# A change to a kernel

A Trainium2 kernel in raw Bass. Each change is traced through the code before it is run; then its result is given, and at the end why.

## The inputs

From the reference program:

~~~python
kernel_name = 'mk_lm_tower_d1_tok_ids768_r4_5d4cfe'
~~~

The reference program's inputs, by name, type and shape:

~~~text
x: int32 [16, 128]
mask_BS_i1_0: int32 [16, 128]
pos_BS: int32 [16, 128]
L0_tok_word_emb: float32 [30522, 192]
L0_tok_pos_emb: float32 [128, 192]
L0_tok_type_emb: float32 [2, 192]
L0_tok_gamma: float32 [192]
L0_tok_beta: float32 [192]
L0_attn_in_proj_weight: float32 [576, 192]
L0_attn_in_proj_bias: float32 [576]
L0_attn_logit_scale: float32 [12, 1, 1]
L0_attn_head_scale: float32 [12, 1, 1]
L0_attn_out_w: float32 [192, 192]
L0_attn_out_b: float32 [192]
L0_ffn_Wqk: float32 [192, 384]
L0_ffn_bqk: float32 [384]
L0_ffn_Wv: float32 [3, 192, 64]
L0_ffn_bv: float32 [3, 64]
L0_ffn_conv_w: float32 [64, 1, 3]
L0_ffn_conv_b: float32 [64]
L0_ffn_glob: float32 [4, 64]
L0_ffn_pos_bias: float32 [64, 64]
L0_ffn_Wg1: float32 [192, 32]
L0_ffn_bg1: float32 [32]
L0_ffn_Wg2: float32 [32, 3]
L0_ffn_bg2: float32 [3]
L0_ffn_Wp: float32 [192, 192]
L0_ffn_bp: float32 [192]
~~~

## The kernel

This version passes the check below. Parts that the changes do not touch are left out, as marked.

~~~python
from contextlib import ExitStack
import concourse.bass as bass
from concourse import mybir
ALU = mybir.AluOpType
ACT = mybir.ActivationFunctionType
AX = mybir.AxisListType
F32 = mybir.dt.float32
F32R = mybir.dt.float32r
F16 = mybir.dt.float16
BF16 = mybir.dt.bfloat16
I32 = mybir.dt.int32
U32 = mybir.dt.uint32
P = 128
# ... lines 14 to 17 left out
def block_kernel(nc, word_ids, type_ids, pos_ids, word_emb, pos_emb, type_emb, gamma, beta,
# ... lines 19 to 21 left out
    C = word_emb.shape[1]
    T = word_ids.shape[1]
    H = logit_scale.shape[0]
    D = C // H
    L = out.shape[0]
    NPOS = P // L
    E = b_g2.shape[0]
    HD = C // E
    G1 = b_g1.shape[0]
    CB = C - P
    NG = 3
    J = H // 2
    U = L // 2
    NQKV = 3 * C
# ... lines 36 to 39 left out
    NW2 = 3 * C + G1
# ... lines 41 to 46 stand in the diff
            return ctx.enter_context(nc.sbuf_tensor(name, shape, dt))
        def pb(name, shape, dt=F32):
            return ctx.enter_context(nc.psum_tensor(name, shape, dt))
        def sem(name):
            return ctx.enter_context(nc.semaphore(name))
        def two(name, shape, dt=F32):
# ... lines 53 to 67 stand in the diff
        ident_h = sb("ident_h", [P, P], F16)
        ident_b = sb("ident_b", [P, P], BF16)
        minus_half = sb("minus_half", [P, 2 * H])
        keep_in = sb("keep_in", [P, 4 * P], F16)
        eps = sb("eps", [P, 3])
        own_pos = sb("own_pos", [P, NPOS], F16)
# ... lines 74 to 80 stand in the diff
        wo_f = sb("wo_f", [P, 2, C])
        wo_s = sb("wo_s", [P, 2, C])
# ... lines 83 to 89 left out
        conv_c = sb("conv_c", [HD, 4])
        wg2_b = sb("wg2_b", [P, E, G1])
# ... lines 92 to 100 stand in the diff
        rs1 = two("rs1", [P, 1])
        nrg = two("nrg", [P, C])
        st2 = two("st2", [P, 6])
        mv2 = two("mv2", [P, 2])
        ve2 = two("ve2", [P, 1])
        rs2 = two("rs2", [P, 1])
        xn = two("xn", [P, 2 * P])
        xt = two("xt", [P, 2, P])
        qkf = two("qkf", [P, 2 * C])
        sq = two("sq", [P, 2 * C])
# ... lines 111 to 119 left out
        rnk = two("rnk", [P, 2 * H])
        unit = two("unit", [P, 2 * C])
        qks = two("qks", [P, 2 * H, 4 * D], F16)
# ... lines 123 to 139 stand in the diff
        LAST = 6
        LO = LAST + 2
        s_ids = sem("ids_loaded")
        s_tabs = sem("tables_loaded")
        s_zero = sem("weights_zeroed")
        s_win = sem("w_in_loaded")
# ... lines 146 to 148 left out
        s_pc = sem("pool_constants")
        s_id = sem("identities_copied")
        s_own = sem("own_positions_built")
# ... lines 152 to 167 stand in the diff
        s_ln2 = sem("rstd2_done")
        s_xn = sem("xn_done")
        s_nd = sem("stats2_dve")
# ... lines 171 to 177 stand in the diff
        s_rn = sem("rnorm_done")
# ... lines 179 to 181 left out
        s_unit = sem("unit_done")
# ... lines 183 to 189 stand in the diff
        s_mx = sem("max_done")
# ... lines 191 to 194 left out
        s_pv = sem("pv_done")
# ... lines 196 to 202 left out
        s_h1 = sem("h1_done")
# ... lines 204 to 211 left out
        p_xl = two("p_xl", [P, 2, 2 * P], F32R)
# ... lines 213 to 219 stand in the diff
        g_lg = sb("g_lg", [P, L * E])
# ... lines 221 to 238 left out
        p_ri = two("p_ri", [P, 2 * E])
# ... lines 240 to 246 stand in the diff
        q_xT = sem("p_x_transposed")
# ... lines 248 to 251 left out
        q_qe = sem("p_qk_copied")
# ... lines 253 to 275 left out
        pQ = [psT, psS]
# ... lines 277 to 283 left out
        def wait(eng, s, value):
            if not isinstance(value, int) or value > 0:
                eng.wait_ge(s, value)
        def steps(eng, stages, n, last, enter=None):
            for s in range(n + last):
                if enter and s == last + 2:
                    enter()
                stages(s, s % 2, lambda off: 0 <= s - off < n)
# ... lines 292 to 296 left out
        pvt = psD[:, 0:NG * P]
        pvo = pvt.rearrange("p (h x) -> p h x", x=SLOT)
# ... lines 299 to 312 stand in the diff
            hs16 = head_scale.rearrange("h a b -> h (a b)")
            sp.dma_start(hs_col[:, 0:1], hs16[0:P // D, :].unsqueeze(1).broadcast_to([P // D, D, 1])).then_inc(s_wop, 16)
            sp.dma_start(hs_col[0:CB, 1:2], hs16[P // D:H, :].unsqueeze(1).broadcast_to([H - P // D, D, 1])).then_inc(s_wop, 16)
            sp.dma_start(wp_f[:, 0, :], w_p[0:P, :]).then_inc(s_wop, 16)
            sp.dma_start(wp_f[0:CB, 1, :], w_p[P:C, :]).then_inc(s_wop, 16)
# ... lines 318 to 321 left out
            for e in range(E):
                dst = slice(2 * C + e * HD, 2 * C + (e + 1) * HD)
# ... lines 324 to 343 left out
            steps(sp, stages2, U, 2)
            for b in range(2):
# ... lines 346 to 374 stand in the diff
                pool.affine_select(out=mm_own[:, p, :], in_=mm_own[:, p, :], compare_op=ALU.is_ge, fill=0.0,
                                   base=L * r0, pattern=[[1, P]], channel_multiplier=-L).then_inc(s_mm, 1)
                wait(pool, s_mm, 4 * p)
                pool.affine_select(out=mm_sel[:], in_=mm_sel[:], compare_op=ALU.not_equal, fill=1.0,
                                   base=-64 * p, pattern=[[-1, J], [0, P]], channel_multiplier=1).then_inc(s_mm, 1)
                pool.wait_ge(s_mm, 4 * p + 1)
                pool.affine_select(out=mm_own[:, p, :], in_=mm_own[:, p, :], compare_op=ALU.is_ge, fill=0.0,
                                   base=L - 1 - L * r0, pattern=[[-1, P]], channel_multiplier=L).then_inc(s_mm, 1)
                pool.wait_ge(s_mm, 4 * p + 3)
                pool.affine_select(out=mm_own[:, p, :], in_=mm_own[:, p, :], compare_op=ALU.not_equal, fill=MASK_K,
                                   base=-(r0 + NPOS), pattern=[[0, P]], channel_multiplier=1).then_inc(s_mm, 1)
            def causal_mask():
                pool.affine_select(out=causal[:], in_=causal[:], compare_op=ALU.is_ge, fill=CAUSAL_OFF, base=0,
                                   pattern=[[0, 2], [-1, P]], channel_multiplier=1).then_inc(s_cz, 1)
# ... lines 389 to 396 left out
            def rnorm(t, b):
# ... lines 398 to 409 left out
                pool.tensor_tensor(nwt_q[:], nwt_y[:], qk_scale[:], ALU.mult).then_inc(s_nw, 1)
                wait(pool, s_nw, 8 * t + 5)
                pool.tensor_tensor(nwt_v[:], nwt_u[:], nwt_y[:], ALU.mult).then_inc(s_nw, 1)
                wait(pool, s_nw, 8 * t + 7)
                pool.tensor_scalar(nwt_w[:], nwt_v[:], -0.5, 1.5, ALU.mult, ALU.add).then_inc(s_nw, 1)
# ... lines 415 to 430 stand in the diff
                if on(1):
                    wait(pool, s_nd, 2 * s)
# ... lines 433 to 442 stand in the diff
                if isinstance(s, int) and s < LO:
                    if s == 0:
                        mask_rows(0)
# ... lines 446 to 453 stand in the diff
                    pool.wait_ge(q_kz, 1)
            steps(pool, stages, T, LAST)
# ... lines 456 to 470 left out
                    gate(s - 2, b)
# ... lines 472 to 482 stand in the diff
                act.wait_ge(s_w2, 16 * 17)
                act.activation(w2_hi[:], w2_f[:], ACT.Copy).then_inc(s_w2h, 1)
# ... lines 485 to 499 stand in the diff
                if isinstance(t, int) and t == 0:
                    act.wait_ge(s_sb, 1)
                act.activation(seed[b][:], ssc[b][:].bitcast(I32), ACT.Exp, bias=seed_bias[:, 0:1], scale=-HALF_LN2 / BITS).then_inc(s_sd, 1)
# ... lines 503 to 535 left out
            def stages(s, b, on):
# ... lines 537 to 557 left out
                if on(4):
# ... lines 559 to 565 stand in the diff
                    late_setup()
            steps(act, stages, T, LAST)
# ... lines 568 to 571 left out
            def p_qkcopy(u, b):
# ... lines 573 to 577 left out
                k01 = pQ[b][:, 0, 2 * P:4 * P].rearrange("p (a n) -> p a n", a=2)
                k2 = pQ[b][HD:P, 1, 0:2 * P]
                f = float(HD) ** -0.5
# ... lines 581 to 587 stand in the diff
                    r = slice(HD * e, HD * (e + 1))
                    act.activation(k[r, 0:2, P * e:P * (e + 1)], k01[r, :, :], ACT.Copy, scale=f).then_inc(q_qe, 1)
                for a in range(2):
                    r = slice(HD * a, HD * (a + 1))
                    act.activation(q2[r, :], pQ[b][0:HD, 1, P * a:P * (a + 1)], ACT.Copy).then_inc(q_qe, 1)
# ... lines 593 to 644 left out
                    p_ytcopy(s - 1, 1 - b)
# ... lines 646 to 652 stand in the diff
            dve.memset(hs_col[:], 1.0).then_inc(s_zero, 1)
            dve.memset(eps[:, 0:2], 1e-5)
            dve.memset(eps[:, 2:3], 1e-12)
# ... lines 656 to 662 stand in the diff
                dve.memset(qks[b][:].rearrange("p h x -> p (h x)").bitcast(U32), 0)
                dve.memset(nmx[b][:].bitcast(U32), 0)
            dve.memset(mm_own[:], MASK_K).then_inc(s_zero, 1)
# ... lines 666 to 681 stand in the diff
                        dve.tensor_scalar(qks[b][:, h0_:h0_ + H, 3 * D:3 * D + NPOS],
                                          own_pos[:].unsqueeze(1).broadcast_to([P, H, NPOS]), f, None, ALU.mult).then_inc(s_qm, 1)
                    dve.memset(qks[b][:, 0:H, 3 * D + NPOS:3 * D + NPOS + 1], -MASK_Q).then_inc(s_qm, 1)
                    dve.memset(qks[b][:, H:2 * H, 3 * D + NPOS:3 * D + NPOS + 1], MASK_K).then_inc(s_qm, 1)
                    for p in range(2):
                        o = 64 * p + J
# ... lines 688 to 705 stand in the diff
                dve.memset(qk_scale[:, H:2 * H], KEY_SCALE).then_inc(s_qsc, 1)
            def mask_sums():
                dve.wait_ge(s_mm, 8)
                dve.tensor_tensor(mm_sum[:], mm_own[:, 0, :], mm_own[:, 1, :], ALU.add).then_inc(s_mm, 1)
                dve.wait_ge(s_mm, 9)
                dve.tensor_tensor(mm_lhs[:], mm_sel[:], mm_sum[:].unsqueeze(1).broadcast_to([P, J, P]), ALU.add).then_inc(s_mm, 1)
            def late_setup():
                dve.wait_ge(s_wop, 16 * 8)
                for c in range(2):
                    dve.tensor_scalar(wo_s[:, c, :], wo_f[:, c, :], hs_col[:, c:c + 1], None, ALU.mult).then_inc(s_ws, 1)
# ... lines 716 to 741 stand in the diff
                dve.scalar_tensor_tensor(h0[:, bass.ds(t, 1), :].rearrange("p a c -> p (a c)"), nrg[b][:], rs1[b][:, 0:1], beta_b[:],
                                         ALU.mult, ALU.add).then_inc(s_aff, 1)
            def stats2(t, b):
                wait(dve, s_aff, 2 * t + 2)
                wait(dve, s_ln2, 2 * t - 2)
                dve.bn_stats(st2[b][:], h0[:, bass.ds(t, 1), :].rearrange("p a c -> p (a c)")).then_inc(s_nd, 1)
                wait(dve, s_nd, 2 * t + 1)
                dve.bn_aggr(mv2[b][:], st2[b][:]).then_inc(s_nd, 1)
# ... lines 750 to 756 stand in the diff
                dve.tensor_reduce(ssq[b][:], sq[b][:].rearrange("p (h d) -> p h d", d=D), AX.X, ALU.add).then_inc(s_ss, 1)
# ... lines 758 to 764 left out
            def maxima(t, b, g):
                wait(dve, s_sc, 3 * t + g + 1)
                wait(dve, s_mT, t - 1)
                dst = nmx[b][:].rearrange("q (p x) -> q p x", p=2)[:, :, 2 * g:2 * g + 2]
                dve.tensor_reduce(dst, psS[:, :, 0:2 * P].rearrange("q p (j c) -> q p j c", j=2), AX.X, ALU.max,
                                  negate=True).then_inc(s_mx, 1)
            def attn_out(t, b):
# ... lines 772 to 775 left out
                dve.tensor_tensor(oa[b][:, 0:C].rearrange("p (h d) -> p h d", d=D), pvo[:, :, 0:D],
                                  rsum[b][:].unsqueeze(2).broadcast_to([P, H, D]), ALU.mult).then_inc(s_oa, 1)
            def residual(t, b):
# ... lines 779 to 816 stand in the diff
                    if s == 3:
                        mask_sums()
# ... lines 819 to 825 stand in the diff
            def p_stats_end(u, b):
                for a in range(2):
                    if isinstance(u, int):
                        wait(dve, q_st, 4 * u + 1 + a)
                    dve.bn_aggr(p_mv[b][:, a, :], p_st[b][:, a, :]).then_inc(q_st, 1)
            def p_norm(u, b):
                wait(dve, q_rs, 2 * u + 2)
                wait(dve, q_xT, u - 1)
                for a in range(2):
                    dve.tensor_scalar(p_xn[b][:, a, 0:C], hb[:, bass.ds(2 * u + a, 1), :].rearrange("p a c -> p (a c)"), p_mv[b][:, a, 0:1],
                                      p_rs[b][:, a:a + 1], ALU.subtract, ALU.mult).then_inc(q_xn, 1)
            def p_lo(u, b):
                wait(dve, q_hi, u + 1)
# ... lines 839 to 845 stand in the diff
                wait(dve, q_cv, 2 * u + 1)
                dve.scalar_tensor_tensor(c[:, :, 0:P - 1], q0[:, :, 1:P], conv_c[:, 2:3], c[:, :, 0:P - 1], ALU.mult, ALU.add).then_inc(q_cv, 1)
            def p_logits(u, b):
                wait(dve, q_gp, u + 1)
                dve.tensor_reduce(g_lg[:, bass.ds(2 * E * u, 2 * E)], p_rw[b][:].rearrange("p a e g -> p (a e) g"), AX.X, ALU.add).then_inc(q_lg, 1)
# ... lines 851 to 955 left out
# ... lines 956 to 995 stand in the diff
# ... lines 996 to 998 left out
                for i in range(4):
                    h0_ = (i // 2) * H + 4 * g + 2 * (i % 2)
                    m = pe.transpose(trb[:, i * P:(i + 1) * P], qks[b][:, h0_:h0_ + 2, :].rearrange("p h x -> p (h x)"), ident_h[:])
                m.then_inc(s_tr, 1)
# ... lines 1003 to 1008 stand in the diff
                        m = pe.matmul(psS[:, p, j * P:(j + 1) * P], qkt[b][r, g, j, :], qkt[b][r, g, 2 + j, :], start=True, stop=True)
                m.then_inc(s_sc, 1)
            def max_transpose(t, b):
                wait(pe, s_mx, 3 * t + 3)
# ... lines 1013 to 1025 left out
                m.then_inc(s_st, 1)
# ... lines 1027 to 1037 stand in the diff
                wait(pe, s_pvc, t + 1)
                for g in range(NG):
                    m = pe.transpose(pvt[:, g * P:(g + 1) * P], pvs[b][:, g * P:(g + 1) * P], ident[:])
                m.then_inc(s_bt, 1)
            def out_transpose(t, b):
                wait(pe, s_oa, t + 1)
                for c in range(2):
                    m = pe.transpose(psD[:, c * P:(c + 1) * P], oa[b][:, c * P:(c + 1) * P], ident[:])
# ... lines 1046 to 1108 stand in the diff
                    pe.wait_ge(s_h1, T)
# ... lines 1110 to 1204 left out
def kernel(**inputs):
# ... lines 1206 to 1212 left out
    def by_tile(ids):
        return ids.reshape(seqs, positions // near, near).transpose(1, 2, 0)
# ... lines 1215 to 1227 stand in the diff
    laid['b_qk'] = a['L0_ffn_bqk'][order]
    laid['w_g2'] = a['L0_ffn_Wg2'].T
    for name, key in (('w_v', 'Wv'), ('b_v', 'bv'), ('conv_w', 'conv_w'), ('conv_b', 'conv_b'), ('w_g1', 'Wg1'),
                      ('b_g1', 'bg1'), ('b_g2', 'bg2'), ('w_p', 'Wp'), ('b_p', 'bp')):
        laid[name] = a['L0_ffn_' + key]
# ... lines 1233 to 1243 left out
~~~

## The check

Each version is built for the chip and then run in the instruction-level simulator with its race detector on. The run must end, and the outputs must be finite and agree with the reference within bounds. A version can fail by a data race, a semaphore race, a deadlock, NaN or inf, wrong values, a read of memory that it has not written, or a refusal by the build. The simulator fills memory that was never written with NaN and refuses most reads of bytes that still belong to an earlier tile. The race detector takes semaphore waits and drains, with what follows from them, as order. Queue order serves between TensorE's matmuls and transposes, except in the row-tile case below; on another engine it does not order a compute instruction's write after an earlier compute instruction's read, whatever the distance. It also counts as data races, when nothing orders them, two engines on one PSUM bank and 32-partition quadrant, reads included; two matmuls from different row tiles of one tiling mode into one bank and quadrant; and two Pool instructions in which different Q7 cores both read or both write the same 16 partitions, the cores being counted from each operand's start partition. A wait on an engine's compute instruction covers its earlier compute instructions. Most reads of SBUF or PSUM bytes last written under another tensor's name are refused, padding included.

## Change 1, to the kernel above

~~~diff
--- before.py
+++ after.py
@@ -41,6 +41,8 @@
     DA = D + 1
     SLOT = 32
     HG = H // NG
+    QV = NQKV // 2
+    NV = 6
     ctx = ExitStack()
     with ctx:
         def sb(name, shape, dt=F32):
@@ -53,15 +55,14 @@
             return [sb(f"{name}{i}", shape, dt) for i in range(2)]
         ids_w = sb("ids_w", [P, T], I32)
         ids_t = sb("ids_t", [P, T], I32)
-        type_f = sb("type_f", [P, T])
-        pos_row_i = sb("pos_row_i", [P, T * P], I32)
-        iota_p = sb("iota_p", [P, 1])
+        ids_p = sb("ids_p", [P, T], I32)
+        ids_c = sb("ids_c", [P, T], I32)
+        pos_0 = sb("pos_0", [P, C])
+        type_0 = sb("type_0", [P, C])
         pos_tab = sb("pos_tab", [P, C])
         type_tab = sb("type_tab", [P, 2, C])
-        type_diff = sb("type_diff", [P, C])
-        pos_tab0 = sb("pos_tab0", [P, C])
-        pos_parts = sb("pos_parts", [P, 3, C], BF16)
-        pos_rest = sb("pos_rest", [P, 1, C])
+        pos_type = sb("pos_type", [P, 2, C])
+        pos_type_d = nc.dram_tensor("pos_type_d", (2 * P, C), F32, kind="Internal").ap()
         gamma_b = sb("gamma_b", [P, C])
         beta_b = sb("beta_b", [P, C])
         ident = sb("ident", [P, P])
@@ -74,7 +75,9 @@
         lscale = sb("lscale", [P, H])
         lscale_min = sb("lscale_min", [P, H])
         qk_scale = sb("qk_scale", [P, 2 * H])
-        wi_f = sb("wi_f", [P, 2, NQKV])
+        wi_f = sb("wi_f", [P, 2, QV])
+        wi_r = sb("wi_r", [P, QV])
+        wl_f = sb("wl_f", [P, 2, QV])
         w2_f = sb("w2_f", [P, 2, NW2])
         w2_hi = sb("w2_hi", [P, 2, NW2], F32R)
         w2_lo = sb("w2_lo", [P, 2, NW2], F32R)
@@ -92,9 +95,6 @@
         bg2_b = sb("bg2_b", [P, E])
         word = sb("word", [P, T, C])
         h0 = sb("h0", [P, T, C])
-        onehot = two("onehot", [P, P], BF16)
-        emb_a = two("emb_a", [P, C])
-        emb_b = two("emb_b", [P, C])
         st1 = two("st1", [P, 6])
         mv1 = two("mv1", [P, 2])
         ve1 = two("ve1", [P, 1])
@@ -123,17 +123,17 @@
         qkt = two("qkt", [P, NG, 4, P], F16)
         nmx = two("nmx", [P, P], F16)
         nmt = two("nmt", [P, P], F16)
-        vnew = two("vnew", [P, C])
-        vaug = two("vaug", [P, H, SLOT])
+        vaug = [sb(f"vaug{i}", [P, H, SLOT]) for i in range(NV)]
         et = two("et", [P, J, 2, P])
         pvs = two("pvs", [P, NG * P])
         rsum = two("rsum", [P, H])
         oa = two("oa", [P, 2 * P])
         ot = two("ot", [P, 2, P])
         h1t = two("h1t", [P, C])
-        psA = pb("psA", [P, 512])
+        psAC = pb("psAC", [P, 2, 512])
+        psA = psAC[:, 0, :]
+        psC = psAC[:, 1, :]
         psB = pb("psB", [P, 512])
-        psC = pb("psC", [P, 512])
         psD = pb("psD", [P, 512])
         psS = pb("psS", [P, 2, 512])
         psT = pb("psT", [P, 2, 512])
@@ -152,16 +152,19 @@
         s_qm = sem("mask_columns_built")
         s_qsc = sem("logit_scales")
         s_tb = sem("tables_added")
-        s_pp = sem("position_parts")
+        s_wc = sem("w_in_centred")
         s_one = sem("ones_columns")
         s_mm = sem("mask_rows_built")
         s_cz = sem("causal_built")
         s_ws = sem("w_out_scaled")
         s_w2h = sem("w2_high")
         s_w2l = sem("w2_low")
-        s_word = [sem(f"word_rows_{i}") for i in range(LO + 1)]
-        s_oh = sem("onehot_built")
-        s_pos = sem("pos_rows_out")
+        s_idx = sem("other_ids_loaded")
+        s_cix = sem("table_index")
+        s_ptd = sem("position_type_table_stored")
+        s_row0 = sem("first_tile_rows")
+        s_word = [sem(f"word_rows_{i}") for i in range(T)]
+        s_pt = [sem(f"position_type_rows_{i}") for i in range(T)]
         s_e1 = sem("embed_dve")
         s_ln1 = sem("rstd1_done")
         s_aff = sem("affine_done")
@@ -171,7 +174,6 @@
         s_qc = sem("qk_copied")
         s_xT = sem("x_transposed")
         s_xc = sem("x_t_copied")
-        s_qk = sem("qk_done")
         s_qkv = sem("qkv_done")
         s_sq = sem("squares_done")
         s_ss = sem("square_sums")
@@ -183,7 +185,6 @@
         s_uh = sem("unit_hi")
         s_ul = sem("unit_lo")
         s_v = sem("v_copied")
-        s_va = sem("v_augmented")
         s_tr = sem("qk_transposed")
         s_qkt = sem("qkt_copied")
         s_sc = sem("scores_done")
@@ -213,7 +214,7 @@
         q_all = sb("q_all", [P, U, 2 * P])
         q2_all = sb("q2_all", [P, U, P])
         k_bd = sb("k_bd", [P, U, 3, 2 * P])
-        q0_raw = [pos_row_i[0:HD, 2 * P * i:2 * P * (i + 1)].bitcast(F32) for i in range(2)]
+        q0_raw = two("q0_raw", [HD, 2 * P])
         v_all = word[:].rearrange("p t c -> p (t c)").rearrange("p (k d) -> p k d", d=HD)
         p_rl = two("p_rl", [P, 2, G1])
         p_rw = two("p_rw", [P, 2, E, G1])
@@ -240,7 +241,7 @@
         p_fc = two("p_fc", [P, 2 * E])
         p_sum = two("p_sum", [P, 2 * E])
         p_yt = two("p_yt", [P, 2, 2 * P])
-        p_o = [x[:].rearrange("p (a n) -> p a n", a=2) for x in qkf]
+        p_o = [x[:].rearrange("p (a n) -> p a n", a=2) for x in sq]
         q_st = sem("p_stats")
         q_rs = sem("p_rstd")
         q_xn = sem("p_xn_done")
@@ -299,14 +300,16 @@
         @block.sync
         def _(sp):
             sp.dma_start(ids_w[:], word_ids).then_inc(s_ids, 16)
-            sp.dma_start(pos_row_i[:], pos_ids.partition_broadcast(P)).then_inc(s_tabs, 16)
+            sp.dma_start(ids_p[:], pos_ids).then_inc(s_idx, 16)
             sp.dma_start(type_tab[:].rearrange("p a c -> p (a c)"),
                          type_emb.rearrange("a c -> (a c)").partition_broadcast(P)).then_inc(s_tabs, 16)
-            sp.dma_start(wi_f[:, 0, :], w_in[0:P, :]).then_inc(s_win, 16)
-            sp.wait_ge(s_zero, 1)
-            sp.dma_start(wi_f[0:CB, 1, :], w_in[P:C, :]).then_inc(s_win, 16)
-            sp.dma_start(wi_f[CB:CB + 1, 1, :], b_in.unsqueeze(0)).then_inc(s_win, 16)
-            sp.wait_ge(s_zero, 3)
+            sp.dma_start(wi_f[:].rearrange("p a n -> p (a n)"), w_in[0:P, :]).then_inc(s_win, 16)
+            for p in range(2):
+                half = slice(p * QV, (p + 1) * QV)
+                sp.dma_start(wi_r[p * CB:(p + 1) * CB - 1, :], w_in[P:C - 1, half]).then_inc(s_win, 16)
+                sp.dma_start(wi_r[(p + 1) * CB - 1:(p + 1) * CB, :], b_in[half].unsqueeze(0)).then_inc(s_win, 16)
+            sp.dma_start(wl_f[:].rearrange("p a n -> p (a n)"), w_in[C - 1, :].partition_broadcast(P)).then_inc(s_win, 16)
+            sp.wait_ge(s_zero, 2)
             sp.dma_start(wo_f[:, 0, :], w_out[0:P, :]).then_inc(s_wop, 16)
             sp.dma_start(wo_f[0:CB, 1, :], w_out[P:C, :]).then_inc(s_wop, 16)
             sp.dma_start(wo_f[CB:CB + 1, 1, :], b_out.unsqueeze(0)).then_inc(s_wop, 16)
@@ -346,29 +349,42 @@
                 sp.wait_ge(s_out[b], 16 * (U // 2))
         @block.gpsimd
         def _(pool):
-            pool.iota(iota_p[:], pattern=[[0, 1]], base=0, channel_multiplier=1,
-                      allow_small_or_imprecise_dtypes=True).then_inc(s_pc, 1)
             pool.memset(ident[:], 0.0).then_inc(s_pc, 1)
-            pool.wait_ge(s_pc, 2)
+            pool.wait_ge(s_pc, 1)
             pool.affine_select(out=ident[:], in_=ident[:], compare_op=ALU.not_equal, fill=1.0, base=0,
                                pattern=[[-1, P]], channel_multiplier=1).then_inc(s_pc, 1)
+            def rows_of(dst, table, ids, t, done):
+                pool.indirect_dma_start(dst, None, table, bass.IndirectOffsetOnAxis(ids[:, t:t + 1].bitcast(U32), 0)).then_inc(done, 16)
+            def gather(t):
+                rows_of(word[:, t, :], word_emb, ids_w, t, s_word[t])
+            def gather_pt(t):
+                if t == 1:
+                    pool.wait_ge(s_cix, 1)
+                    pool.wait_ge(s_ptd, 16)
+                pool.wait_ge(s_word[t], 16)
+                pool.indirect_dma_start(word[:, t, :], None, pos_type_d,
+                                        bass.IndirectOffsetOnAxis(ids_c[:, t:t + 1].bitcast(U32), 0),
+                                        compute_op=ALU.add).then_inc(s_pt[t], 16)
             pool.wait_ge(s_ids, 16)
-            def gather(t):
-                pool.indirect_dma_start(
-                    word[:, t, :], None, word_emb,
-                    bass.IndirectOffsetOnAxis(ids_w[:, t:t + 1].bitcast(U32), 0)).then_inc(s_word[min(t, LO)], 16)
-            for t in range(2):
+            gather(0)
+            pool.wait_ge(s_idx, 32)
+            rows_of(pos_0[:], pos_emb, ids_p, 0, s_pt[0])
+            rows_of(type_0[:], type_emb, ids_t, 0, s_pt[0])
+            for t in range(1, 3):
                 gather(t)
             pool.memset(own_pos[:], 1.0).then_inc(s_pc, 1)
-            pool.wait_ge(s_pc, 4)
+            pool.wait_ge(s_pc, 3)
             pool.affine_select(out=own_pos[:], in_=own_pos[:], compare_op=ALU.is_ge, fill=0.0, base=0,
                                pattern=[[-L, NPOS]], channel_multiplier=1).then_inc(s_pc, 1)
-            pool.wait_ge(s_pc, 5)
+            pool.wait_ge(s_pc, 4)
             pool.affine_select(out=own_pos[:], in_=own_pos[:], compare_op=ALU.is_ge, fill=0.0, base=L - 1,
                                pattern=[[L, NPOS]], channel_multiplier=-1).then_inc(s_own, 1)
-            for t in range(2, 8):
+            for t in range(3, 6):
                 gather(t)
-            LATER_WORDS = ((8,), (9, 10), (), (11, 12), (13,), (14,), (15,), ())
+            gather_pt(1)
+            gather_pt(2)
+            LATER_WORDS = ((6, 7), (8, 9), (10, 11), (12, 13), (14, 15))
+            LATER_ROWS = ((3,), (4,), (5,), (6,), (7,), (8,), (9,), (10,), (11,), (12,), (13,), (14,), (15,))
             def mask_rows(p):
                 pool.wait_ge(s_zero, 6)
                 r0 = 64 * p + J
@@ -415,16 +431,12 @@
                 wait(pool, s_nw, 8 * t + 8)
                 wait(pool, s_unit, t - 1)
                 pool.tensor_tensor(rnk[b][:], nwt_w[:], nwt_q[:], ALU.mult).then_inc(s_rn, 1)
-            def augment_v(t, b):
-                wait(pool, s_v, t + 1)
-                wait(pool, s_pv, 3 * (t - 1))
-                pool.tensor_copy(vaug[b][:, :, 0:D], vnew[b][:].rearrange("p (h d) -> p h d", d=D)).then_inc(s_va, 1)
             def unit_lo(t, b):
                 wait(pool, s_uh, 2 * t + 2)
                 u = unit[b][:].rearrange("p (h d) -> p h d", d=D)
                 pool.tensor_tensor(qks[b][:, 0:H, D:2 * D], u[:, 0:H, :], qks[b][:, 0:H, 0:D], ALU.subtract).then_inc(s_ul, 1)
                 pool.tensor_tensor(qks[b][:, H:2 * H, 2 * D:3 * D], u[:, H:2 * H, :], qks[b][:, H:2 * H, 0:D], ALU.subtract).then_inc(s_ul, 1)
-            pool.wait_ge(s_zero, 4)
+            pool.wait_ge(s_zero, 3)
             def stages(s, b, on):
                 if on(2):
                     squares(s - 2, b)
@@ -433,10 +445,8 @@
                     rstd(ve2[1 - b], rs2[1 - b], mv2[1 - b], eps[:, 0:1], s_ln2, s - 1)
                 if on(2):
                     rnorm(s - 2, b)
-                if on(3):
-                    augment_v(s - 3, 1 - b)
-                if on(0):
-                    wait(pool, s_e1, 4 * s + 4)
+                if on(0):
+                    wait(pool, s_e1, 2 * s + 2)
                     rstd(ve1[b], rs1[b], mv1[b], eps[:, 2:3], s_ln1, s)
                 if on(3):
                     unit_lo(s - 3, 1 - b)
@@ -446,8 +456,12 @@
                         causal_mask()
                     if s == 1:
                         mask_rows(1)
+                if s < len(LATER_WORDS):
                     for t in LATER_WORDS[s]:
                         gather(t)
+                if s < len(LATER_ROWS):
+                    for t in LATER_ROWS[s]:
+                        gather_pt(t)
                 if isinstance(s, int) and s == T + 2:
                     pool.wait_ge(s_ul, 2 * T)
                     pool.memset(k_bd[:], 0.0).then_inc(q_kz, 1)
@@ -472,11 +486,13 @@
             steps(pool, stages2, U, 3)
         @block.scalar
         def _(act):
+            act.dma_start(ids_t[:], type_ids).then_inc(s_idx, 16)
             act.dma_start(pos_tab[:], pos_emb).then_inc(s_tabs, 16)
-            act.dma_start(ids_t[:], type_ids).then_inc(s_tabs, 16)
             act.dma_start(gamma_b[:], gamma.partition_broadcast(P)).then_inc(s_misc, 16)
             act.dma_start(beta_b[:], beta.partition_broadcast(P)).then_inc(s_misc, 16)
             act.dma_start(lscale[:], logit_scale.rearrange("h a b -> (h a b)").partition_broadcast(P)).then_inc(s_misc, 16)
+            act.wait_ge(s_tb, 1)
+            act.dma_start(pos_type_d.rearrange("(a p) c -> p a c", a=2), pos_type[:]).then_inc(s_ptd, 16)
             act.wait_ge(s_qsc, 1)
             act.activation(qk_scale[:, 0:H], lscale_min[:], ACT.Exp).then_inc(s_qsc, 1)
             def late_setup():
@@ -485,15 +501,15 @@
             def copy_xt(t, b):
                 wait(act, s_xT, t + 1)
                 wait(act, s_qkv, t - 1)
-                act.activation(xt[b][:].rearrange("p a n -> p (a n)"), psA[:, 2 * P:4 * P], ACT.Copy).then_inc(s_xc, 1)
+                act.activation(xt[b][:], psAC[:, :, QV:QV + P], ACT.Copy).then_inc(s_xc, 1)
             def copy_qk(t, b):
-                wait(act, s_qk, t + 1)
+                wait(act, s_qkv, t + 1)
                 wait(act, s_unit, t - 1)
-                act.activation(qkf[b][:], psC[:, 0:2 * C], ACT.Copy).then_inc(s_qc, 1)
-            def copy_v(t, b):
-                wait(act, s_qkv, t + 1)
-                wait(act, s_va, t - 1)
-                act.activation(vnew[b][:], psA[:, 0:C], ACT.Copy).then_inc(s_v, 1)
+                act.activation(qkf[b][:].rearrange("p (a n) -> p a n", a=2), psAC[:, :, 0:C], ACT.Copy).then_inc(s_qc, 1)
+            def copy_v(t, i):
+                wait(act, s_pv, 3 * (t - NV + 1))
+                v = vaug[i][:].rearrange("p (a h) x -> p a h x", a=2)[:, :, :, 0:D]
+                act.activation(v, psAC[:, :, C:QV].rearrange("p a (h d) -> p a h d", d=D), ACT.Copy).then_inc(s_v, 1)
             def seed_norms(t, b):
                 wait(act, s_ss, 2 * t + 2)
                 wait(act, s_rn, t - 1)
@@ -559,7 +575,7 @@
                     copy_max(s - 4, b)
                 if on(1):
                     copy_qk(s - 1, 1 - b)
-                    copy_v(s - 1, 1 - b)
+                    copy_v(s - 1, (s - 1) % NV)
                 if on(5):
                     copy_ot(s - 5, 1 - b)
                 if isinstance(s, int) and s == LAST:
@@ -581,7 +597,7 @@
                 if isinstance(u, int) and u == 0:
                     act.wait_ge(q_kz, 1)
                 wait(act, q_cv, 2 * (u - 1))
-                act.activation(q0_raw[b], pQ[b][0:HD, 0, 0:2 * P], ACT.Copy).then_inc(q_qe, 1)
+                act.activation(q0_raw[b][:], pQ[b][0:HD, 0, 0:2 * P], ACT.Copy).then_inc(q_qe, 1)
                 act.activation(q[0:HD, :], pQ[b][0:HD, 0, 0:2 * P], ACT.Identity, bias=conv_c[:, 3:4], scale=conv_c[:, 1:2]).then_inc(q_qe, 1)
                 act.activation(q[HD:P, :], pQ[b][HD:P, 0, 0:2 * P], ACT.Copy).then_inc(q_qe, 1)
                 for e in range(2):
@@ -646,7 +662,6 @@
             unrolled(stages3, U, 2)
         @block.vector
         def _(dve):
-            dve.memset(wi_f[:, 1, :], 0.0).then_inc(s_zero, 1)
             dve.memset(w2_f[:, 1, :], 0.0).then_inc(s_zero, 1)
             dve.memset(wo_f[:, 1, :], 0.0)
             dve.memset(wp_f[:, 1, :], 0.0)
@@ -656,7 +671,7 @@
             dve.memset(minus_half[:], -0.5).then_inc(s_zero, 1)
             dve.memset(seed_bias[:], HALF_LN2 * (127.0 - MID)).then_inc(s_sb, 1)
             dve.memset(keep_in[:], 1.0).then_inc(s_id, 1)
-            dve.wait_ge(s_pc, 3)
+            dve.wait_ge(s_pc, 2)
             dve.tensor_copy(ident_h[:], ident[:]).then_inc(s_id, 1)
             dve.tensor_copy(ident_b[:], ident[:]).then_inc(s_id, 1)
             for b in range(2):
@@ -666,16 +681,30 @@
             dve.memset(mm_sel[:], 0.0).then_inc(s_zero, 1)
             dve.memset(causal[:], 0.0).then_inc(s_zero, 1)
             for b in range(2):
-                for tile in (xn[b], oa[b]):
-                    dve.memset(tile[:, C:C + 1], 1.0)
-                    dve.memset(tile[:, C + 1:2 * P], 0.0)
+                dve.memset(xn[b][:, C - 1:C], 1.0)
+                dve.memset(xn[b][:, 2 * P - 1:2 * P], 1.0)
+                dve.memset(oa[b][:, C:C + 1], 1.0)
+                dve.memset(oa[b][:, C + 1:2 * P], 0.0)
                 dve.memset(p_xn[b][:, :, C:C + 1], 1.0)
                 dve.memset(p_xn[b][:, :, C + 1:2 * P], 0.0)
-                dve.memset(p_yt[b][HD:HD + 1, 1, :], 1.0)
-                dve.memset(vaug[b][:, :, D:DA], 1.0)
-                dve.memset(vaug[b][:, :, DA:SLOT], 0.0).then_inc(s_one, 1)
+                dve.memset(p_yt[b][HD:HD + 1, 1, :], 1.0).then_inc(s_one, 1)
+            for i in range(NV):
+                dve.memset(vaug[i][:, :, D:DA], 1.0)
+                dve.memset(vaug[i][:, :, DA:SLOT], 0.0).then_inc(s_one, 1)
+            def tables():
+                dve.wait_ge(s_idx, 32)
+                dve.scalar_tensor_tensor(ids_c[:], ids_t[:], float(P), ids_p[:], ALU.mult, ALU.add).then_inc(s_cix, 1)
+                dve.wait_ge(s_tabs, 32)
+                dve.tensor_tensor(pos_type[:], type_tab[:], pos_tab[:].unsqueeze(1).broadcast_to([P, 2, C]), ALU.add).then_inc(s_tb, 1)
+            def centre_w():
+                dve.wait_ge(s_win, 16 * 6)
+                dve.tensor_tensor(wi_f[:], wi_f[:], wl_f[:], ALU.subtract).then_inc(s_wc, 1)
+                for p in range(2):
+                    rows = slice(p * CB, (p + 1) * CB - 1)
+                    dve.tensor_tensor(wi_r[rows, :], wi_r[rows, :], wl_f[rows, p, :], ALU.subtract).then_inc(s_wc, 1)
+            tables()
             dve.wait_ge(s_own, 1)
-            dve.wait_ge(s_zero, 7)
+            dve.wait_ge(s_zero, 6)
             def mask_columns():
                 for b in range(2):
                     for h0_, f in ((0, MASK_Q), (H, MASK_K)):
@@ -688,18 +717,7 @@
                         dve.tensor_scalar(nmx[b][:, o:o + NPOS], own_pos[:], MASK_Q, None, ALU.mult).then_inc(s_qm, 1)
                         dve.memset(nmx[b][:, o + NPOS:o + NPOS + 1], -MASK_Q).then_inc(s_qm, 1)
             mask_columns()
-            dve.wait_ge(s_tabs, 64)
-            dve.tensor_tensor(type_diff[:], type_tab[:, 1, :], type_tab[:, 0, :], ALU.subtract).then_inc(s_tb, 1)
-            dve.tensor_tensor(pos_tab0[:], pos_tab[:], type_tab[:, 0, :], ALU.add).then_inc(s_tb, 1)
-            dve.tensor_copy(type_f[:], ids_t[:]).then_inc(s_tb, 1)
-            dve.wait_ge(s_tb, 2)
-            dve.tensor_copy(pos_parts[:, 0, :], pos_tab0[:]).then_inc(s_pp, 1)
-            dve.wait_ge(s_pp, 1)
-            dve.tensor_tensor(pos_rest[:, 0, :], pos_tab0[:], pos_parts[:, 0, :], ALU.subtract).then_inc(s_pp, 1)
-            dve.wait_ge(s_pp, 2)
-            dve.tensor_copy(pos_parts[:, 1, :], pos_rest[:, 0, :]).then_inc(s_pp, 1)
-            dve.wait_ge(s_pp, 3)
-            dve.tensor_tensor(pos_parts[:, 2, :], pos_rest[:, 0, :], pos_parts[:, 1, :], ALU.subtract).then_inc(s_pp, 1)
+            centre_w()
             def early_setup():
                 dve.wait_ge(s_misc, 16 * 3)
                 dve.tensor_scalar(lscale_min[:], lscale[:], LOG_SCALE_MAX, None, ALU.min).then_inc(s_qsc, 1)
@@ -716,26 +734,22 @@
             def w2_setup():
                 dve.wait_ge(s_w2h, 1)
                 dve.tensor_tensor(w2_lo[:], w2_f[:], w2_hi[:].bitcast(F32), ALU.subtract).then_inc(s_w2l, 1)
-            def build_onehot(t, b):
-                wait(dve, s_pos, t - 1)
-                dve.tensor_scalar(onehot[b][:], pos_row_i[:, bass.ts(t, P)], iota_p[:, 0:1], None, ALU.is_equal).then_inc(s_oh, 1)
-            def embed(t, b):
-                if isinstance(t, int) and t < LO:
-                    dve.wait_ge(s_word[t], 16)
-                dve.scalar_tensor_tensor(emb_a[b][:], type_diff[:], type_f[:, bass.ds(t, 1)],
-                                         word[:, bass.ds(t, 1), :].rearrange("p a c -> p (a c)"), ALU.mult, ALU.add).then_inc(s_e1, 1)
-            def embed_rows(t, b):
-                wait(dve, s_e1, 4 * t + 1)
-                wait(dve, s_pos, t + 1)
-                dve.tensor_tensor(emb_b[b][:], emb_a[b][:], psA[:, 0:C], ALU.add).then_inc(s_e1, 1)
+            def first_rows():
+                dve.wait_ge(s_word[0], 16)
+                dve.wait_ge(s_pt[0], 32)
+                dve.tensor_tensor(word[:, 0, :], word[:, 0, :], pos_0[:], ALU.add).then_inc(s_row0, 1)
+                dve.wait_ge(s_row0, 1)
+                dve.tensor_tensor(word[:, 0, :], word[:, 0, :], type_0[:], ALU.add).then_inc(s_row0, 1)
+                dve.wait_ge(s_row0, 2)
             def embed_stats(t, b):
-                wait(dve, s_e1, 4 * t + 2)
-                dve.bn_stats(st1[b][:], emb_b[b][:]).then_inc(s_e1, 1)
-                wait(dve, s_e1, 4 * t + 3)
+                if t > 0:
+                    dve.wait_ge(s_pt[t], 16)
+                dve.bn_stats(st1[b][:], word[:, t, :]).then_inc(s_e1, 1)
+                wait(dve, s_e1, 2 * t + 1)
                 dve.bn_aggr(mv1[b][:], st1[b][:]).then_inc(s_e1, 1)
             def centre(t, b):
-                wait(dve, s_e1, 4 * t + 4)
-                dve.scalar_tensor_tensor(nrg[b][:], emb_b[b][:], mv1[b][:, 0:1], gamma_b[:], ALU.subtract, ALU.mult).then_inc(s_aff, 1)
+                wait(dve, s_e1, 2 * t + 2)
+                dve.scalar_tensor_tensor(nrg[b][:], word[:, t, :], mv1[b][:, 0:1], gamma_b[:], ALU.subtract, ALU.mult).then_inc(s_aff, 1)
             def normalise(t, b):
                 wait(dve, s_ln1, 2 * t + 2)
                 wait(dve, s_aff, 2 * t + 1)
@@ -750,7 +764,9 @@
             def normalise2(t, b):
                 wait(dve, s_ln2, 2 * t + 2)
                 wait(dve, s_xT, t - 1)
-                dve.tensor_scalar(xn[b][:, 0:C], h0[:, bass.ds(t, 1), :].rearrange("p a c -> p (a c)"), mv2[b][:, 0:1], rs2[b][:, 0:1],
+                dve.tensor_scalar(xn[b][:, 0:P], h0[:, t, 0:P], mv2[b][:, 0:1], rs2[b][:, 0:1], ALU.subtract, ALU.mult)
+                dve.tensor_scalar(xn[b][:, P:2 * P].rearrange("p (a n) -> p a n", a=2)[:, :, 0:CB - 1],
+                                  h0[:, t, P:C - 1].unsqueeze(1).broadcast_to([P, 2, CB - 1]), mv2[b][:, 0:1], rs2[b][:, 0:1],
                                   ALU.subtract, ALU.mult).then_inc(s_xn, 1)
             def square_sums(t, b):
                 wait(dve, s_sq, t + 1)
@@ -779,38 +795,33 @@
                 wait(dve, s_pr, t + 1)
                 if not isinstance(t, int) or t >= 2:
                     wait(dve, s_st1[b], (t - b) * 8)
-                dve.tensor_tensor(h1t[b][:], psA[:, 0:C], h0[:, bass.ds(t, 1), :].rearrange("p a c -> p (a c)"), ALU.add).then_inc(s_h1, 1)
-            dve.wait_ge(s_pc, 1)
+                dve.tensor_tensor(h1t[b][:], psS[:, 0, 2 * P:2 * P + C], h0[:, bass.ds(t, 1), :].rearrange("p a c -> p (a c)"), ALU.add).then_inc(s_h1, 1)
             dve.wait_ge(s_misc, 16 * 3)
             def stages(s, b, on):
-                if on(0):
-                    build_onehot(s, b)
-                    embed(s, b)
+                if s == 0:
+                    first_rows()
+                if on(1):
+                    normalise2(s - 1, 1 - b)
                 if on(3):
                     units(s - 3, 1 - b)
-                if on(6):
-                    residual(s - 6, b)
                 if on(2):
                     square_sums(s - 2, b)
                 if on(4):
                     maxima(s - 4, b, 0)
                 if on(0):
-                    embed_rows(s, b)
-                if on(1):
-                    normalise2(s - 1, 1 - b)
+                    embed_stats(s, b)
                 if on(4):
                     maxima(s - 4, b, 1)
                 if on(0):
-                    embed_stats(s, b)
+                    centre(s, b)
+                    normalise(s, b)
+                    stats2(s, b)
                 if on(4):
                     maxima(s - 4, b, 2)
-                if on(0):
-                    centre(s, b)
-                    normalise(s, b)
                 if on(5):
                     attn_out(s - 5, 1 - b)
-                if on(0):
-                    stats2(s, b)
+                if on(6):
+                    residual(s - 6, b)
                 if isinstance(s, int):
                     if s == 0:
                         early_setup()
@@ -819,7 +830,7 @@
                         late_setup()
                     if s == T + 1:
                         w2_setup()
-            steps(dve, stages, T, LAST, lambda: dve.wait_ge(s_word[LO], 16 * (T - LO)))
+            steps(dve, stages, T, LAST)
             def p_stats(u, b):
                 for a in range(2):
                     dve.bn_stats(p_st[b][:, a, :], hb[:, bass.ds(2 * u + a, 1), :].rearrange("p a c -> p (a c)")).then_inc(q_st, 1)
@@ -839,7 +850,7 @@
                 dve.tensor_tensor(p_xl[b][:].rearrange("p a n -> p (a n)"), pX[b][:],
                                   p_xh[b][:].bitcast(F32).rearrange("p a n -> p (a n)"), ALU.subtract).then_inc(q_lo, 1)
             def p_conv(u, b):
-                q0 = q0_raw[b].rearrange("p (a n) -> p a n", a=2)
+                q0 = q0_raw[b][:].rearrange("p (a n) -> p a n", a=2)
                 c = q_all[0:HD, bass.ds(u, 1), :].rearrange("p o (a n) -> p (o a) n", a=2)
                 wait(dve, q_qe, 9 * u + 2)
                 dve.scalar_tensor_tensor(c[:, :, 1:P], q0[:, :, 0:P - 1], conv_c[:, 0:1], c[:, :, 1:P], ALU.mult, ALU.add).then_inc(q_cv, 1)
@@ -956,40 +967,31 @@
             unrolled(stages3, U, 2)
         @block.tensor
         def _(pe):
-            WARM_END = {4: 10, 5: 0}
             def keep_warm(bank, n, width=P):
                 for _ in range(n):
                     pe.matmul(bank[:, 0:width], ident_h[:], keep_in[:, 0:width], start=True, stop=True)
-            pe.wait_ge(s_pc, 3)
+            pe.wait_ge(s_pc, 2)
             pe.wait_ge(s_id, 3)
             keep_warm(psT[:, 0, :], 60)
-            pe.wait_ge(s_pp, 4)
-            def pos_rows(t, b):
-                wait(pe, s_oh, t + 1)
-                wait(pe, s_h1, t - 5)
-                wait(pe, s_v, t - 1)
-                for k in range(3):
-                    m = pe.matmul(psA[:, 0:C], onehot[b][:], pos_parts[:, k, :], start=(k == 0), stop=(k == 2))
-                m.then_inc(s_pos, 1)
             def x_transpose(t, b):
                 wait(pe, s_xn, t + 1)
-                wait(pe, s_e1, 4 * (t + 1) + 2 if not isinstance(t, int) else 4 * min(t + 1, T - 1) + 2)
-                wait(pe, s_h1, t - 4)
-                for c in range(2):
-                    m = pe.transpose(psA[:, (c + 2) * P:(c + 3) * P], xn[b][:, c * P:(c + 1) * P], ident[:])
+                wait(pe, s_v, t)
+                if t == 0:
+                    pe.wait_ge(s_one, 2)
+                pe.transpose(psA[:, QV:QV + P], xn[b][:, 0:P], ident[:])
+                m = pe.transpose(psC[:, QV:QV + P], xn[b][:, P:2 * P], ident[:])
                 m.then_inc(s_xT, 1)
-            def qk_product(t, b):
+            def qkv_wide(t, b):
                 wait(pe, s_xc, t + 1)
-                wait(pe, s_qc, t)
-                if isinstance(t, int) and t == 0:
-                    pe.wait_ge(s_win, 48)
-                    pe.wait_ge(s_one, 2)
-                for c in range(2):
-                    m = pe.matmul(psC[:, 0:2 * C], xt[b][:, c, :], wi_f[:, c, 0:2 * C], start=(c == 0), stop=(c == 1))
-                m.then_inc(s_qk, 1)
-            def v_product(t, b):
-                for c in range(2):
-                    m = pe.matmul(psA[:, 0:C], xt[b][:, c, :], wi_f[:, c, 2 * C:3 * C], start=(c == 0), stop=(c == 1))
+                wait(pe, s_v, t)
+                if t == 0:
+                    pe.wait_ge(s_wc, 3)
+                for p in range(2):
+                    pe.matmul(psAC[:, p, 0:QV], xt[b][:, 0, :], wi_f[:, p, :], start=True, stop=False, skip_group_check=True)
+            def qkv_narrow(t, b):
+                for p in range(2):
+                    r = slice(64 * p, 64 * p + 64)
+                    m = pe.matmul(psAC[:, p, 0:QV], xt[b][r, 1, :], wi_r[r, :], start=False, stop=True, skip_group_check=True)
                 m.then_inc(s_qkv, 1)
             def transposes(t, b, g):
                 wait(pe, s_ul, 2 * t + 2)
@@ -1003,6 +1005,8 @@
             def scores(t, b, g):
                 wait(pe, s_qkt, 3 * t + g + 1)
                 wait(pe, s_mx, 3 * t + g)
+                if g == 0:
+                    wait(pe, s_h1, t - 2)
                 for j in range(2):
                     for p in range(2):
                         r = slice(64 * p, 64 * p + 64)
@@ -1027,11 +1031,13 @@
             def weighted(t, b, g):
                 wait(pe, s_ex, 3 * t + g + 1)
                 if g == 0:
-                    wait(pe, s_va, t + 1)
+                    wait(pe, s_v, t + 1)
+                if t + g == 0:
+                    pe.wait_ge(s_one, 2 + NV)
                 for j in range(2):
                     for p in range(2):
                         i = 2 * j + p
-                        m = pe.matmul(pvt[SLOT * i:SLOT * (i + 1), g * P:(g + 1) * P], vaug[b][:, HG * g + i, :],
+                        m = pe.matmul(pvt[SLOT * i:SLOT * (i + 1), g * P:(g + 1) * P], vaug[t % NV][:, HG * g + i, :],
                                       et[b][:, 2 * g + j, p, :], start=True, stop=True)
                 m.then_inc(s_pv, 1)
             def back_transpose(t, b):
@@ -1046,63 +1052,57 @@
                 m.then_inc(s_oT, 1)
             def project(t, b):
                 wait(pe, s_ot, t + 1)
-                wait(pe, s_v, t + 5 if not isinstance(t, int) else min(t + 5, T))
+                wait(pe, s_mx, min(3 * (t + 3), 3 * T))
+                wait(pe, s_h1, t)
                 if isinstance(t, int) and t == 0:
                     pe.wait_ge(s_ws, 2)
                 for c in range(2):
-                    m = pe.matmul(psA[:, 0:C], ot[b][:, c, :], wo_s[:, c, :], start=(c == 0), stop=(c == 1))
+                    m = pe.matmul(psS[:, 0, 2 * P:2 * P + C], ot[b][:, c, :], wo_s[:, c, :], start=(c == 0), stop=(c == 1))
                 m.then_inc(s_pr, 1)
             def stages(s, b, on):
                 if on(5):
                     scores_t(s - 5, 1 - b, 0)
                 if on(4):
                     transposes(s - 4, b, 0)
-                if on(6):
-                    project(s - 6, b)
                 if on(5):
                     scores_t(s - 5, 1 - b, 1)
                     weighted(s - 5, 1 - b, 0)
                 if on(4):
                     scores(s - 4, b, 0)
+                if on(1):
+                    x_transpose(s - 1, 1 - b)
+                if on(4):
                     transposes(s - 4, b, 1)
-                if on(0):
-                    pos_rows(s, b)
+                if 0 < s < 5:
+                    keep_warm(psT[:, 0, :], 14)
                 if on(5):
                     scores_t(s - 5, 1 - b, 2)
                     weighted(s - 5, 1 - b, 1)
                 if on(4):
                     scores(s - 4, b, 1)
                     transposes(s - 4, b, 2)
-                if isinstance(s, int) and 0 < s < 5:
-                    keep_warm(psT[:, 0, :], 14)
-                if on(1):
-                    x_transpose(s - 1, 1 - b)
+                if on(1):
+                    qkv_wide(s - 1, 1 - b)
+                if on(4):
+                    scores(s - 4, b, 2)
                 if on(5):
                     weighted(s - 5, 1 - b, 2)
-                if on(4):
-                    scores(s - 4, b, 2)
-                if isinstance(s, int) and 0 < s < 5:
+                if on(1):
+                    qkv_narrow(s - 1, 1 - b)
+                if 0 < s < 5 or s > T:
                     keep_warm(psT[:, 0, :], 14)
-                if on(1):
-                    qk_product(s - 1, 1 - b)
-                elif isinstance(s, int) and s > T:
-                    wait(pe, s_qc, T)
-                    keep_warm(psC, 12)
                 if on(4):
                     max_transpose(s - 4, b)
                 if on(5):
                     back_transpose(s - 5, 1 - b)
-                if on(1):
-                    v_product(s - 1, 1 - b)
-                if isinstance(s, int) and s in WARM_END:
-                    wait(pe, s_qc, s)
-                    keep_warm(psC, WARM_END[s])
-                if isinstance(s, int) and s > T:
-                    keep_warm(psC, 6)
+                if on(6):
+                    project(s - 6, b)
+                if s == 4 or s > T:
+                    keep_warm(psT[:, 0, :], 10)
                 if on(5):
                     out_transpose(s - 5, 1 - b)
             steps(pe, stages, T, LAST)
-            keep_warm(psC, 30, 4 * P)
+            keep_warm(psT[:, 0, :], 30, 4 * P)
             def p_xT(u, b):
                 wait(pe, q_xn, 2 * u + 2)
                 if isinstance(u, int) and u == 0:
@@ -1215,13 +1215,17 @@
     laid = {
         'word_ids': by_tile(a['x']).reshape(-1, 128).T,
         'type_ids': by_tile(a['mask_BS_i1_0']).reshape(-1, 128).T,
-        'pos_ids': by_tile(a['pos_BS']).reshape(-1),
+        'pos_ids': by_tile(a['pos_BS']).reshape(-1, 128).T,
         'word_emb': a['L0_tok_word_emb'], 'pos_emb': a['L0_tok_pos_emb'], 'type_emb': a['L0_tok_type_emb'],
         'gamma': a['L0_tok_gamma'], 'beta': a['L0_tok_beta'],
         'w_in': a['L0_attn_in_proj_weight'].T, 'b_in': a['L0_attn_in_proj_bias'],
         'logit_scale': a['L0_attn_logit_scale'], 'head_scale': a['L0_attn_head_scale'],
         'w_out': a['L0_attn_out_w'].T, 'b_out': a['L0_attn_out_b'],
     }
+    c = a['L0_tok_word_emb'].shape[1]
+    apart = _np.concatenate([_np.arange(c), _np.arange(2 * c, 5 * c // 2), _np.arange(c, 2 * c), _np.arange(5 * c // 2, 3 * c)])
+    laid['w_in'] = laid['w_in'][:, apart]
+    laid['b_in'] = laid['b_in'][apart]
     hd = a['L0_ffn_Wqk'].shape[1] // 6
     order = _np.concatenate([_np.arange(hd) + hd * e for e in (0, 1, 3, 4, 2, 5)])
     laid['w_qk'] = a['L0_ffn_Wqk'][:, order]
~~~

### Trace

1. Hunks in order.
 - QV, NV added. pos_row_i, type_f, iota_p, pos_parts, onehot, emb_a/b, vnew removed; ids_p, ids_c, pos_0, type_0, pos_type and DRAM pos_type_d added.
 - wi_f split into wi_f [P,2,QV] and wi_r, with wl_f; vaug has six slots; psA and psC become the two banks of psAC.
 - Semaphores: s_wc, s_idx, s_cix, s_ptd, s_row0, 16 s_word and 16 s_pt in; s_oh, s_pos, s_pp, s_qk, s_va out.
 - q0_raw gets its own buffer; p_o aliases sq.
 - sync: new loads. Pool: gathers, accumulating gathers, augment_v gone. ACT: table store, copies. DVE: memsets, tables, centre_w, embedding, stage order. PE: QKV product, projection in psS, keep_warm in psT, order. Host: pos_ids layout and permuted w_in, b_in.

2. Sizes. The printed shapes fit C=192, H=12, D=16, CB=64, T=16, HD=64, E=3, so QV=288. SBUF loses 8192 (pos_row_i), 3584 (onehot, emb), 1536 (vnew) and about 3.5 KiB of tables. It gains 6144 (vaug), 2048 (q0_raw), 3072 (pos_0, type_0, pos_type) and 1152 net for w_in. It shrinks. PSUM is 2+1+1+2+2 = 8 banks, as before.

3. QKV arithmetic. normalise2 writes xn 0:128, then views 128:256 as [2,64] and writes 63 of each; columns 191 and 255 are ones. The operand is `h0[:, t, P:C - 1]`, 63 wide. Feature 191 is dropped: a normalised row sums to zero, so sum x_i w_i equals the sum over i<191 of x_i (w_i - w_191). centre_w subtracts wl_f from wi_f and from rows 0:63 and 64:127 of wi_r, leaving bias rows 63 and 127. Six loads give s_win 96, the waited value, and fill all 128 rows of wi_r. Both SBUF inputs of each subtraction start in one quadrant. The values are right.

4. Column order. `apart` is q, v heads 0-5, k, v heads 6-11. Halves of 288 hold q+v and k+v. copy_qk takes columns 0:192 of each bank, so q then k; copy_v takes 192:288 as (6,16) into `(a h)`. They agree.

5. Accumulation. Does anything clear bits between wide and narrow? x_transpose(t) precedes wide; between wide and narrow come only scores (psS) and weighted (psD). Wide has start=True on both banks, narrow start=False. Narrow p=0 is row tile 0 into the first bank, p=1 row tile 64 into the second, so the two never share a bank. The wide matmul is of another tiling mode, the full array. The Trainium skill, "PSUM — Partial Sum Buffer", names the collision for different row tiles of one mode. `xt[b][r, 1, :]` and `wi_r[r, :]` start at the same partition, and both copies of the tail are in xt[:,1,:].

6. psAC hazards. Transpose waits s_v t: copy_v(t-1), after copy_qk(t-1) on ACT. Wide waits s_xc t+1, so copy_xt has finished. Copies wait s_qkv t+1. xt reuse waits s_qkv t-1. DVE no longer touches these banks before phase two.

7. vaug slots. copy_v(6) writes slot 0 after s_pv 3*(6-6+1)=3, all three groups of tile 0; copy_v(15), slot 3, waits 30, tile 9 complete. weighted waits s_v t+1 and at t=0 s_one 2+6=8, the total incremented. x_transpose waits s_one 2, after both xn pairs.

8. s_zero now counts w2_f 1, hs_col 2, minus_half 3, mm_own 4, mm_sel 5, causal 6. Waits are 2, 3, 6, 6; mask_rows at 6 is reachable and now also covers causal. s_pc: ident 1,2; own_pos 3,4; waits 1,2,3,4 match.

9. Embedding. ids_c = 128*type + pos is below 256, exact in fp32. pos_type_d row a*128+p is type a plus pos p. ACT stores it after s_tb 1; Pool waits s_cix and s_ptd 16 before gather_pt(1). Each accumulating DMA waits s_word[t] 16, and issues from GpSimd, where "DMA: Bandwidth & Descriptors" allows accumulate. Tile 0 waits s_word[0] 16 and s_pt[0] 32, both gathers complete, then two adds with s_row0 between. Gathers cover 0..15: 0-2, 3-5, then ten in stages 0-4. Accumulates cover 1,2 then 3..15 in stages 0-12, ahead of their DVE stages.

10. Startup cycle? Pool blocks in gather_pt(1) on s_ptd; ACT stores after s_tb; DVE's tables() needs only s_pc 2 (issued earlier), s_idx and s_tabs 32. DVE then waits s_own, which Pool incremented before gather_pt. The store precedes ACT's s_qsc wait. No cycle.

11. DVE reuse. On DVE queue order does not cover a write after a read. stats2(t) rewrites st2 and mv2 after `wait(dve, s_aff, 2 * t + 2)`, its own latest instruction, covering normalise2(t-2). mv1 is rewritten after earlier s_aff and s_ln1 waits. xn waits s_xT t-1. Closed.

12. Projection. At stage 10, project(4) waits s_mx 21, all maxima of tile 6, the tile scored in that stage. scores(7,0) in stage 11 waits s_h1 5, which residual(4) gives. So psS bank 0 passes maxima, project, residual, scores in order. First project(0): s_mx 9, tiles 0-2, at stage 6 after maxima(2). Last, project(15): min gives 48. Phase two waits s_h1 T.

13. project formerly preceded weighted and waited s_ot. Does weighted(t,0) now write psD under copy_ot(t-1)? It waits s_ex 3t+1. exp(t,0) depends on scores_t(t), issued in PE stage t+5, after nmt from ACT stage t+4. copy_ot(t-1) ends ACT stage t+4, before that exp. The ACT wait covers it. ot reuse is covered by out_transpose coming after the older project.

14. keep_warm in psT for s=17..20 while ACT reads psT? weighted(s-5,2) is issued first and waits s_ex for the third exp, so those reads ended. The next scores_t is on PE's own queue. The bank max_transpose uses is in left-out lines; if it were psT, the second keep_warm could meet copy_max. Nothing printed shows that.

15. Steady-state cycle? DVE now runs normalise(s) before maxima(s-4,2). normalise needs Pool rstd(s), after rnorm(s-2), which needs seed_norms(s-2) and square_sums(s-2); the latter is earlier in the DVE stage. After copy_max in ACT only copy_qk, copy_v, copy_ot and late_setup are printed, so seed_norms is not behind max_transpose. DVE normalise2(s-1) needs rstd2 after squares(s-2), fed by copy_qk(s-2) of the previous ACT stage. Free.

16. PE's qkv_wide now waits s_xc before weighted(s-5,2). A cycle would need the pvs copy ahead of copy_xt on ACT. Those lines are left out, so this remains open; copy_xt is at least ahead of copy_max.

17. Phase two. q0_raw is written and read under its own name with its old waits. p_o on sq comes after square_sums(15), long finished by s_h1 T. word is last read by centre(15), before v_all is filled.

18. No failure follows from printed lines. The riskiest new access is project writing psS bank 0 between score groups; it is closed by the s_mx wait before it and `wait(pe, s_h1, t - 2)` in scores. The residual doubts are the hidden ACT order and the bank of max_transpose. The forecast is a pass.

Verdict before the run: it passes the check (chance of passing: 77 in 100).

### Result

The version passed the check.

## Why change 1 passed

A near version failed with a data race:

~~~text
PsumBankConflict: PSUM bank conflict (core 0): PE WRITE(psS) and the earlier DVE READ(psS) both use PSUM bank 4, partitions 0-31, and nothing orders them: the earlier instruction is DVE instruction #342 and engine PE is only synchronized with DVE instructions through #341.
Prior Instruction I-2568 : DVE TensorTensor wait:S[h1_spread_1]>=96 out=[dt.float32@h1t1_set:[[192, 128], [1, 192]]] in=[dt.float32@psS_set+256:[[1024, 128], [1, 192]], dt.float32@h0_set+2496:[[3072, 128], [1, 192]]] op=AluOpType.add  update:S[h1_done]++1
[cut]
~~~

From that version to this one:

~~~diff
--- before.py
+++ after.py
@@ -1054,4 +1054,5 @@
                 wait(pe, s_ot, t + 1)
                 wait(pe, s_mx, min(3 * (t + 3), 3 * T))
+                wait(pe, s_h1, t)
                 if isinstance(t, int) and t == 0:
                     pe.wait_ge(s_ws, 2)
~~~

The weakest place is project's new home, `psS[:, 0, 2 * P:2 * P + C]`, which residual reads on DVE. The line that holds it is project's own `wait(pe, s_h1, t)`.

Up to tile 13 another wait also covers this. Before project(t), scores(t+2,0) has waited `s_h1, t - 2`, that is s_h1 ≥ t, so residual(t-1) is done. Scores end with tile 15 in stage 19, where the wait is for 13 (residual(12)). The s_mx wait is capped at 48, the last maxima of tile 15, which stand before residual(13) in DVE stage 19; so for project(14) and project(15) it covers the residuals only through residual(12).

The near version lacks only the s_h1 line. In its message h0 offset 2496 = 13·192 and h1_spread_1 ≥ 96 = (13-1)·8, so DVE #342 is residual(13). The PE write is cut; it is likely project(14), stage 20. PE knows DVE through #341, likely attn_out(14), which stands just before residual(13) and is awaited by out_transpose(14). With the line, project(14) waits s_h1 ≥ 14 and project(15) waits 15.

The deciding rule is one bank and 32-partition quadrant with two unordered engines. It comes from the message and from the skill page on PSUM, which reports a hardware error and wrong data.

The trace in hindsight. The forecast was right. Step 12 came closest but never used project's own s_h1 wait.
- Step 12, "So psS bank 0 passes maxima, project, residual, scores in order": false after tile 15. No scores follow project(13), so only `wait(pe, s_h1, t)` orders residual(13) before project(14) and residual(14) before project(15).
- Step 18, "closed by the s_mx wait before it and `wait(pe, s_h1, t - 2)` in scores": the near version had both and raced.
- Step 14, "s=17..20": keep_warm runs for 17 to 21; stage 21 has no exp, so nothing changes.

Steps 13 to 16 leaned on left-out ACT and PE lines. The pass settles, for the simulator, the doubts on ACT order and max_transpose's bank.

To carry over. When a matmul output moves into a PSUM bank that other work shares, check the last trips: if the instruction whose wait ordered the bank's reader has stopped issuing, another wait, the writer's own or an earlier one on its engine, must cover that reader.
